# A change to a kernel

A Trainium2 kernel in Tile for eight cores. Each change is traced through the code before it is run; then its result is given, and at the end why.

## The inputs

From the reference program:

~~~python
kernel_name = 'mk_prb_d2_jaxref_r8_cee307'
~~~

The reference program's inputs, by name, type and shape, before any split over the cores:

~~~text
L0_attn_x: bfloat16 [8, 512, 128]
L0_attn_W_DKV: bfloat16 [128, 32]
L0_attn_W_UK: bfloat16 [32, 128]
L0_attn_W_UV: bfloat16 [32, 128]
L0_attn_W_UQ: bfloat16 [128, 128]
L0_attn_W_O: bfloat16 [128, 128]
L0_ffn_w_gate: bfloat16 [352, 128]
L0_ffn_w_up: bfloat16 [352, 128]
L0_ffn_w_down: bfloat16 [128, 352]
L1_attn_qkv_w: bfloat16 [384, 128]
L1_attn_qkv_b: bfloat16 [384]
L1_attn_out_w: bfloat16 [128, 128]
L1_attn_out_b: bfloat16 [128]
L1_attn_decay_alpha: bfloat16 [16]
L1_ffn_Wg: bfloat16 [128, 32]
L1_ffn_W1: bfloat16 [32, 128, 128]
L1_ffn_b1: bfloat16 [32, 128]
L1_ffn_W2: bfloat16 [32, 128, 128]
L1_ffn_b2: bfloat16 [32, 128]
~~~

## The kernel

This version passes the check below.

~~~python
import numpy as np
import ml_dtypes
import concourse.bass as bass
from concourse import mybir
F = mybir.ActivationFunctionType
A = mybir.AluOpType
X = mybir.AxisListType.X
E = mybir.EngineType
BF = mybir.dt.bfloat16
F16 = mybir.dt.float16
F32 = mybir.dt.float32
U16 = mybir.dt.uint16
U32 = mybir.dt.uint32
I32 = mybir.dt.int32
BOUND0 = 64.0
BOUND1 = 30.0
def input_shard_spec():
    ax8 = ("core_a", "core_b", "hbm")
    return {"L0_attn_x": (ax8, None, None), "L0_ffn_w_gate": (ax8, None), "L0_ffn_w_up": (ax8, None), "L0_ffn_w_down": (ax8, None)}
def kernel(tc, ins, outs):
    nc = tc.nc
    V, S, G, T = nc.vector, nc.scalar, nc.gpsimd, nc.tensor
    ISQ = float(1.0 / np.sqrt(8.0))
    p = np.arange(128)
    bf = ml_dtypes.bfloat16
    c_id = nc.inline_tensor(np.eye(128).astype(np.float16), name="c_id")
    cb_np = np.zeros((128, 400), np.float32)
    cb_np[:, 0:128] = np.eye(128)
    cb_np[:, 128:256] = np.where(p[:, None] > p[None, :], -30000.0, 0.0)
    cb_np[:, 256:272] = p[:, None] // 8 == np.arange(16)[None, :]
    cb_np[:, 272:400] = 1.0
    c_cb = nc.inline_tensor(cb_np.astype(bf), name="c_cb")
    misc = np.zeros((128, 96), np.float32)
    for j in range(4):
        misc[:, j] = p // 8 % 4 == j
    misc[:, 4] = -p
    misc[:, 5] = -(128 - p)
    for d in (1, 2, 3):
        misc[:, 5 + d] = -(128 * d - p)
        misc[:, 8 + d] = -(p + 128 * (d - 1))
    misc[:, 12:16] = -0.5
    misc[:, 16:48] = np.arange(32)[None, :]
    misc[:, 48:64] = 1.0
    misc[:, 64:80] = p[:, None] // 8 == np.arange(16)[None, :]
    c_misc = nc.inline_tensor(misc, name="c_misc")
    c_dist = nc.inline_tensor(np.abs(p[:, None] - p[None, :]).astype(np.float32), name="c_dist")
    qi = p[:, None, None] + 128 * np.arange(4)[None, :, None]
    ki = np.arange(512)[None, None, :]
    c_mask4 = nc.inline_tensor(np.where(ki > qi, -1e30, 0.0).astype(np.float32), name="c_mask4")
    c_dist4 = nc.inline_tensor(np.abs(ki - qi).astype(np.float32), name="c_dist4")
    with (
        tc.sbuf_pool(name="cst", bufs=1) as cst,
        tc.sbuf_pool(name="wk", bufs=2) as wk,
        tc.sbuf_pool(name="wk1", bufs=1) as wk1,
        tc.sbuf_pool(name="pp", bufs=4) as pp,
        tc.sbuf_pool(name="pP", bufs=6) as pP,
        tc.psum_pool(name="psS", bufs=2) as psS,
        tc.psum_pool(name="psC", bufs=1) as psC,
        tc.psum_pool(name="psM", bufs=3) as psM,
        tc.tile_pool(name="dr", bufs=1, space=bass.MemoryType.DRAM) as dr,
    ):
        def ct(shape, dt, name):
            return cst.tile(shape, dt, name=name)
        def mm(shape, dt=F32):
            return psM.tile(shape, dt, name="mm", tag="mm")
        def load(dst, src, eng=None):
            (eng or nc.sync).dma_start(out=dst, in_=src)
        def sload(dst, src):
            nc.scalar.dma_start(out=dst, in_=src)
        nhalf = ct([128, 4], F32, "nhalf")
        x = ct([128, 4, 128], BF, "x")
        abc = ct([128, 16], BF, "abc")
        ident = ct([128, 128], F16, "ident")
        wgu = ct([88, 128], BF, "wgu")
        wdn = ct([16, 352], BF, "wdn")
        wdkv = ct([128, 32], BF, "wdkv")
        wuq = ct([128, 128], BF, "wuq")
        wukv = ct([32, 2, 128], BF, "wukv")
        ms = ct([128, 96], F32, "ms")
        cb = ct([128, 400], BF, "cb")
        dist = ct([128, 128], F32, "dist")
        wo = ct([128, 128], BF, "wo")
        qkvw = ct([128, 3, 128], BF, "qkvw")
        qkb = ct([128, 2], BF, "qkb")
        vb = ct([128, 128], BF, "vb")
        outw = ct([128, 128], BF, "outw")
        outb = ct([128, 128], BF, "outb")
        wg = ct([128, 32], BF, "wg")
        b2 = ct([32, 128], BF, "b2")
        b1p = ct([128, 128], BF, "b1p")
        w1 = ct([128, 32, 128], BF, "w1")
        w2 = ct([128, 32, 128], BF, "w2")
        dum = ct([1, 1], F32, "dum")
        load(x[:], ins["L0_attn_x"][0].rearrange("(n p) d -> p n d", p=128))
        sload(abc[:], ins["L1_attn_decay_alpha"][None, :].to_broadcast([128, 16]))
        load(cb[:], c_cb[:, :])
        sload(dist[:], c_dist[:, :])
        load(wdkv[:], ins["L0_attn_W_DKV"][:, :])
        load(wukv[:, 0], ins["L0_attn_W_UK"][:, :])
        load(wukv[:, 1], ins["L0_attn_W_UV"][:, :])
        load(ident[:], c_id[:, :])
        load(wgu[0:44], ins["L0_ffn_w_gate"][:, :])
        load(wgu[44:88], ins["L0_ffn_w_up"][:, :])
        load(wdn[:], ins["L0_ffn_w_down"][:, :])
        load(wuq[:], ins["L0_attn_W_UQ"][:, :])
        load(ms[:], c_misc[:, :])
        load(wo[:], ins["L0_attn_W_O"][:, :])
        load(qkvw[:], ins["L1_attn_qkv_w"].rearrange("(t o) i -> o t i", o=128))
        load(outb[:], ins["L1_attn_out_b"][None, :].to_broadcast([128, 128]))
        load(qkb[:], ins["L1_attn_qkv_b"][0:256].rearrange("(t o) -> o t", o=128))
        load(vb[:], ins["L1_attn_qkv_b"][256:384][None, :].to_broadcast([128, 128]))
        load(outw[:], ins["L1_attn_out_w"][:, :])
        load(wg[:], ins["L1_ffn_Wg"][:, :])
        load(b2[:], ins["L1_ffn_b2"][:, :])
        V.memset(b1p[:], 0.0)
        load(b1p[0:32], ins["L1_ffn_b1"][:, :])
        for i in range(4):
            load(w1[:, 8 * i:8 * i + 8], ins["L1_ffn_W1"][8 * i:8 * i + 8].rearrange("e d h -> d e h"))
        for i in range(4):
            load(w2[:, 8 * i:8 * i + 8], ins["L1_ffn_W2"][8 * i:8 * i + 8].rearrange("e h d -> h e d"))
        identb, neg, hsel, one_b = cb[:, 0:128], cb[:, 128:256], cb[:, 256:272], cb[0:16, 272:400]
        def layernorm_stats(src, n, name):
            st = wk.tile([128, n, 6], F32, name=name + "st")
            mv = wk.tile([128, n, 2], F32, name=name + "mv")
            for i in range(n):
                V.bn_stats(out=st[:, i], in_=src(i))
            for i in range(n):
                V.bn_aggr(out=mv[:, i], in_=st[:, i])
            rs = wk.tile([128, n], F32, name=name + "rs")
            G.tensor_scalar(out=rs[:], in0=mv[:, :, 1], scalar1=1e-5, scalar2=1.0, op0=A.add, op1=A.mult)
            G.tensor_tensor(out=rs[:], in0=rs[:], in1=nhalf[:, 0:n], op=A.pow)
            return mv, rs
        def guard(qf_, kT_, bound, tag, nm):
            mx2 = wk.tile([16, 2], F32, name="gm" + tag)
            sqs = []
            for t, src in ((0, qf_), (1, kT_)):
                sq = wk.tile([128, 512], BF, name="sq")
                V.tensor_tensor(out=sq[:], in0=src[:], in1=src[:], op=A.mult)
                ph_ = mm([16, 512])
                T.matmul(ph_[:], hsel, sq[:], start=True, stop=True)
                sqs.append(ph_)
            for t in range(2):
                V.tensor_reduce(out=mx2[:, t:t + 1], in_=sqs[t][:], axis=X, op=A.max)
            fl = wk.tile([16, 1], BF, name="gf" + tag)
            V.tensor_scalar(out=fl[:], in0=mx2[:, 0:1], scalar1=mx2[:, 1:2], scalar2=bound * abs(bound), op0=A.mult, op1=A.is_gt)
            pf = mm([128, 1])
            T.matmul(pf[:], one_b, fl[:], start=True, stop=True)
            ok = ct([128, 1], F32, "ok" + tag)
            V.tensor_scalar(out=ok[:], in0=pf[:], scalar1=0.5, scalar2=None, op0=A.is_lt)
            mcols = ms[:, 0:4] if nm == 4 else ms[:, 64:80]
            mko = ct([128, nm], F32, "mko" + tag)
            V.tensor_scalar(out=mko[:], in0=mcols, scalar1=ok[:, 0:1], scalar2=None, op0=A.mult)
            bad = ct([1, 1], I32, "bad" + tag)
            V.tensor_scalar(out=bad[:], in0=ok[0:1], scalar1=0.5, scalar2=None, op0=A.is_lt)
            return ok, bad, mko
        def ctx_T(cxr, src, ok=None):
            ctn = wk.tile([128, 16, 8], F16, name="ctn")
            if ok is None:
                V.tensor_tensor(out=ctn[:], in0=src, in1=cxr.unsqueeze(2).to_broadcast([128, 16, 8]), op=A.mult)
            else:
                V.scalar_tensor_tensor(out=ctn[:], in0=src, scalar=ok, in1=cxr.unsqueeze(2).to_broadcast([128, 16, 8]),
                                       op0=A.mult, op1=A.mult)
            pt = mm([128, 128], F16)
            T.transpose(pt[:], ctn[:].rearrange("p h d -> p (h d)"), ident[:])
            cT_ = wk.tile([128, 128], F16, name="ctxT")
            V.tensor_copy(cT_[:], pt[:])
            return cT_
        def safe_attention(bad, q_, k_, v_of, bias4, coef, wo_, res):
            rv = nc.values_load(bad[:], min_val=0, max_val=1, skip_runtime_bounds_check_because="0/1 flag")
            with tc.If(rv > 0):
                with tc.For_i(0, 4, 1) as qb:
                    qs = bass.ds(qb * 128, 128)
                    bt = wk1.tile([128, 512], F32, name="sbias")
                    load(bt[:], bias4[:, bass.ds(qb, 1)].rearrange("p o k -> p (o k)"))
                    cx = psC.tile([128, 16, 9], F32, name="cx", tag="cx")
                    for h in range(16):
                        r = slice(32 * (h // 4), 32 * (h // 4) + 32)
                        q1 = wk1.tile([128, 128], F16, name="sq1")
                        V.tensor_scalar(out=q1[r], in0=q_[r, qs], scalar1=ms[r, h % 4:h % 4 + 1], scalar2=None, op0=A.mult)
                        ps = psS.tile([128, 512], F32, name="s", tag="s")
                        T.matmul(ps[:], q1[r], k_[r], start=True, stop=True)
                        sc = wk1.tile([128, 512], F32, name="ssc")
                        V.scalar_tensor_tensor(out=sc[:], in0=bt[:], scalar=coef(h), in1=ps[:], op0=A.mult, op1=A.add)
                        m_ = wk1.tile([128, 1], F32, name="sm")
                        V.tensor_reduce(out=m_[:], in_=sc[:], axis=X, op=A.max)
                        V.tensor_scalar(out=m_[:], in0=m_[:], scalar1=-1.0, scalar2=None, op0=A.mult)
                        P = wk1.tile([128, 512], F16, name="sP")
                        S.activation(P[:], sc[:], F.Exp, bias=m_[:, 0:1])
                        pt = mm([128, 4, 128], F16)
                        for kb in range(4):
                            T.transpose(pt[:, kb], P[:, 128 * kb:128 * kb + 128], ident[:])
                        PT = wk1.tile([128, 4, 128], F16, name="sPT")
                        V.tensor_copy(PT[:], pt[:])
                        for kb in range(4):
                            T.matmul(cx[:, h], PT[:, kb], v_of(kb, h), start=h == 0 and kb == 0, stop=h == 15 and kb == 3, skip_group_check=True)
                    rc = wk1.tile([128, 16], F32, name="rc")
                    V.reciprocal(out=rc[:], in_=cx[:, :, 8])
                    cT_ = ctx_T(rc[:], cx[:, :, 0:8])
                    acc = mm([128, 128])
                    T.matmul(acc[:], cT_[:], wo_, start=True, stop=True)
                    rv_ = res[:, bass.ds(qb, 1)].rearrange("p o d -> p (o d)")
                    V.tensor_tensor(out=rv_, in0=acc[:], in1=rv_, op=A.add)
        def qstats(nat, P, n, nb, tag, pre=1.0, tie=False, wp=None):
            wp = wp or wk1
            am = wp.tile([P, n, nb], F32, name="am" + tag)
            V.tensor_reduce(out=am[:], in_=nat, axis=X, op=A.max, apply_absolute_value=True)
            sc = wp.tile([P, n, nb], F32, name="sc" + tag)
            V.tensor_scalar(out=sc[:], in0=am[:], scalar1=pre / 6.0, scalar2=1e-12, op0=A.mult, op1=A.max)
            r = wp.tile([P, n, nb], F32, name="r" + tag)
            V.tensor_scalar(out=r[:], in0=sc[:], scalar1=(1.0 + 2.0 ** -22 if tie else 1.0) / pre, scalar2=None, op0=A.mult)
            sh = wp.tile([P, n, nb], F16, name="sh" + tag)
            V.tensor_copy(sh[:], sc[:])
            V.reciprocal(out=r[:], in_=r[:])
            return r, sh
        def qscale(src, st, P, n, nb, tag, f32=True, tt=None, wp=None):
            wp = wp or wk1
            xs = wp.tile([P, n, 16, nb], F32 if f32 else F16, name="xs" + tag)
            (tt or V).tensor_tensor(out=xs[:], in0=src, in1=st[0][:].unsqueeze(2).to_broadcast([P, n, 16, nb]), op=A.mult)
            return xs
        def qround(xs, st, P, n, nb, out, tag, f32=True, tt=None, wp=None):
            wp = wp or wk1
            tt = tt or V
            D_, I_, M_, C_ = (F32, I32, 0x7F800000, 1.5 * 2.0 ** 22) if f32 else (F16, U16, 0x7C00, 768.0)
            e = wp.tile([P, n, 16, nb], D_, name="e" + tag)
            V.tensor_scalar(out=e[:].bitcast(I_), in0=xs[:].bitcast(I_), scalar1=M_, scalar2=None, op0=A.bitwise_and)
            V.tensor_scalar(out=e[:], in0=e[:], scalar1=1.0, scalar2=C_, op0=A.max, op1=A.mult)
            tt.tensor_tensor(out=xs[:], in0=xs[:], in1=e[:], op=A.add)
            tt.tensor_tensor(out=xs[:], in0=xs[:], in1=e[:], op=A.subtract)
            tt.tensor_tensor(out=out, in0=xs[:], in1=st[1][:].unsqueeze(2).to_broadcast([P, n, 16, nb]), op=A.mult)
        CH = ((0, 128), (128, 128), (256, 96))
        x1 = ct([128, 4, 128], F32, "x1")
        x1b = ct([128, 4, 128], F32, "x1b")
        xr = ct([128, 4, 128], F32, "xr")
        va = ct([128, 4, 16, 9], F16, "va")
        va1 = ct([128, 4, 16, 9], F32, "va1")
        qm = ct([128, 16, 512], F16, "qm")
        kT = ct([128, 512], F16, "kT")
        qf = ct([128, 512], F16, "qf")
        minew = ct([128, 136], F16, "minew")
        everyw = ct([128, 8, 136], F16, "everyw")
        xqT = ct([128, 512], F16, "xqT")
        dtab = ct([128, 16, 128], BF, "dtab")
        tab = ct([128, 8, 16], F32, "tab")
        al = ct([128, 16], F32, "al")
        nal = ct([128, 16], F32, "nal")
        targ = ct([128, 8, 16], F32, "targ")
        ax = ct([128, 16], F32, "ax")
        def attn0(qb, cx=None, part=slice(None)):
            first = cx is None
            if first:
                cx = psC.tile([128, 16, 9], F32, name="cx", tag="cx")
            units = [(kb, gp) for kb in range(qb, -1, -1) for gp in range(2)]
            for kb, gp in units[part]:
                ps = psS.tile([128, 2, 4, 128], F32, name="s", tag="s")
                for gi in range(2):
                    g = 2 * gp + gi
                    r = slice(32 * g, 32 * g + 32)
                    T.matmul(ps[:, gi], kT[r, 128 * kb:128 * kb + 128], qm[r, 0:4, 128 * qb:128 * qb + 128], start=True, stop=True)
                P = pP.tile([128, 2, 4, 128], BF, name="P", tag="P")
                S.activation(P[:], ps[:], F.Exp)
                if kb == qb:
                    G.affine_select(out=P[:], in_=P[:], pattern=[[0, 2], [0, 4], [1, 128]], compare_op=A.is_ge, fill=0.0, base=0, channel_multiplier=-1)
                for gi in range(2):
                    for j in range(4):
                        h = 4 * (2 * gp + gi) + j
                        T.matmul(cx[:, h], P[:, gi, j], va[:, kb, h], start=first, stop=(kb, gp, gi, j) == (0, 1, 1, 3), skip_group_check=True)
                        first = False
            return cx
        hh2 = {}
        def ffn_gate(i):
            if i % 2 == 0:
                hh2[0] = wk.tile([128, 2, 16, 22], F32, name="hh")
            pg = mm([128, 22, 16])
            T.matmul(pg[:].rearrange("p b j -> p (b j)"), xqT[:, 128 * i:128 * i + 128], everyw[:, :, 0:44], start=True, stop=True)
            pu = mm([128, 22, 16])
            T.matmul(pu[:].rearrange("p b j -> p (b j)"), xqT[:, 128 * i:128 * i + 128], everyw[:, :, 44:88], start=True, stop=True)
            th = wk.tile([128, 22, 16], F32, name="th")
            S.activation(th[:], pg[:], F.Tanh, scale=0.5)
            return hh2[0], th, pg, pu
        def ffn_h(i, g_):
            hh, th, pg, pu = g_
            h1 = wk.tile([128, 22, 16], F32, name="h1")
            V.scalar_tensor_tensor(out=h1[:], in0=th[:], scalar=1.0, in1=pg[:], op0=A.add, op1=A.mult)
            V.tensor_tensor(out=hh[:, i % 2].rearrange("p j b -> p b j"), in0=h1[:], in1=pu[:], op=A.mult)
        def ffn_quant(hh):
            hq = wk.tile([128, 2, 16, 22], F16, name="hq")
            st = qstats(hh[:].rearrange("p n j b -> p n b j"), 128, 2, 22, "h", pre=0.5, wp=wk)
            xs = qscale(hh[:], st, 128, 2, 22, "h", f32=False, wp=wk)
            qround(xs, st, 128, 2, 22, hq[:], "h", f32=False, wp=wk)
            return hq
        def ffn_hT(hq):
            res = []
            for k_ in range(2):
                hf = hq[:, k_].rearrange("p j b -> p (j b)")
                pt = mm([128, 3, 128], F16)
                for c, (o, w) in enumerate(CH):
                    T.transpose(pt[0:w, c], hf[:, o:o + w], ident[:])
                hT = pp.tile([128, 3, 128], F16, name="hT", tag="hT")
                V.tensor_copy(hT[:, 0:2], pt[:, 0:2])
                V.tensor_copy(hT[0:96, 2], pt[0:96, 2])
                res.append(hT)
            return res
        def out0(i, cx, _):
            rc = wk.tile([128, 16], F32, name="rc")
            V.reciprocal(out=rc[:], in_=cx[:, :, 8])
            cT_ = ctx_T(rc[:], cx[:, :, 0:8], ok0[:, 0:1])
            return cT_
        def x1_of(i, cT_, hT):
            acc = mm([128, 128])
            for c, (o, w) in enumerate(CH):
                T.matmul(acc[:], hT[0:w, c], everyw[0:w, :, 88 + 16 * c:104 + 16 * c], start=c == 0, stop=False)
            T.matmul(acc[:], cT_[:], wo[:], start=False, stop=True)
            V.tensor_tensor(out=x1[:, i], in0=acc[:], in1=xr[:, i], op=A.add)
            G.tensor_tensor(out=x1b[:, i], in0=x1[:, i], in1=outb[:], op=A.add)
        xn2T = ct([128, 512], F16, "xn2T")
        def ln2_stats(i0):
            return layernorm_stats(lambda i: x1[:, i0 + i], 2, "l1")
        def ln2_apply(i0, mr):
            for k_ in range(2):
                i = i0 + k_
                xn2 = wk.tile([128, 128], F16, name="xn2")
                V.tensor_scalar(out=xn2[:], in0=x1[:, i], scalar1=mr[0][:, k_, 0:1], scalar2=mr[1][:, k_:k_ + 1], op0=A.subtract, op1=A.mult)
                pt = mm([128, 128], F16)
                T.transpose(pt[:], xn2[:], ident[:])
                V.tensor_copy(xn2T[:, 128 * i:128 * i + 128], pt[:])
        hg = ct([128, 4, 32, 128], BF, "hg")
        def moe1(i):
            for e8 in range(4):
                ph = psS.tile([128, 2, 4, 128], F32, name="s", tag="s")
                for gi in range(2):
                    e0 = 8 * e8 + 4 * gi
                    for k_ in range(4):
                        T.matmul(ph[:, gi, k_], w1[:, e0 + k_], xn2T[:, 128 * i:128 * i + 128], start=k_ == 0, stop=False, skip_group_check=True)
                    T.matmul(ph[:, gi], b1p[:], identb[:, e0:e0 + 4].unsqueeze(2).to_broadcast([128, 4, 128]), start=False, stop=True, skip_group_check=True)
                S.activation(hg[:, i, 8 * e8:8 * e8 + 8].rearrange("p (a b) t -> p a b t", a=2), ph[:], F.Gelu)
        wqkvT = ct([128, 3, 128], BF, "wqkvT")
        outwT = ct([128, 128], BF, "outwT")
        with tc.manual_schedule(engines={E.Activation, E.DVE, E.Pool}):
            G.memset(nhalf[:], -0.5)
            G.memset(va[:], 1.0)
            G.memset(va1[:], 1.0)
            V.memset(dum[:], 0.0)
            V.memset(minew[:, 88:136], 0.0)
            S.activation(dum[:], dum[:], F.Exp)
            S.activation(ax[:], abc[:], F.Abs)
            S.activation(ax[:], ax[:], F.Exp, scale=-1.0)
            S.activation(ax[:], ax[:], F.Ln, bias=1.0)
            mv, rs = layernorm_stats(lambda i: x[:, i], 4, "l0")
            pw = mm([32, 128], BF)
            T.transpose(pw[:], wdkv[:], identb)
            wdT_ = wk1.tile([32, 128], BF, name="wdT_")
            V.tensor_copy(wdT_[:], pw[:])
            pw2 = mm([128, 256])
            T.matmul(pw2[:], wdT_[:], wukv[:].rearrange("p a b -> p (a b)"), start=True, stop=True)
            wkv = wk1.tile([128, 256], F16, name="wkv")
            V.tensor_copy(wkv[:], pw2[:])
            V.scalar_tensor_tensor(out=al[:], in0=abc[:], scalar=0.0, in1=ax[:], op0=A.max, op1=A.add)
            V.tensor_scalar(out=nal[:], in0=al[:], scalar1=-1.0, scalar2=None, op0=A.mult)
            xn = wk1.tile([128, 4, 128], F16, name="xn")
            xnT = wk1.tile([128, 512], F16, name="xnT")
            pt = mm([128, 512], F16)
            for i in range(4):
                V.tensor_scalar(out=xn[:, i], in0=x[:, i], scalar1=mv[:, i, 0:1], scalar2=rs[:, i:i + 1], op0=A.subtract, op1=A.mult)
                T.transpose(pt[:, 128 * i:128 * i + 128], xn[:, i], ident[:])
            for h in range(8):
                S.activation(dtab[:, h], dist[:], F.Exp, scale=nal[:, h:h + 1])
            wgn = wgu[:].rearrange("p (n b j) -> p n b j", n=1, j=16)
            stg = qstats(wgn, 88, 1, 8, "wg", tie=True)
            V.tensor_copy(xnT[:], pt[:])
            xsg = qscale(wgn.rearrange("p n b j -> p n j b"), stg, 88, 1, 8, "wg", tt=G)
            pk = mm([128, 512])
            T.matmul(pk[:], wkv[:, 0:128], xnT[:], start=True, stop=True)
            S.copy(kT[:], pk[:])
            pq = mm([128, 512])
            T.matmul(pq[:], wuq[:], xnT[:], start=True, stop=True)
            wdnn = wdn[:].rearrange("p (n b j) -> p n b j", n=1, j=16)
            std = qstats(wdnn, 16, 1, 22, "wd", tie=True)
            xsd = qscale(wdnn.rearrange("p n b j -> p n j b"), std, 16, 1, 22, "wd", tt=G)
            V.tensor_scalar(out=qf[:], in0=pq[:], scalar1=ISQ, scalar2=None, op0=A.mult)
            pv = mm([128, 4, 128])
            for i in range(4):
                T.matmul(pv[:, i], xnT[:, 128 * i:128 * i + 128], wkv[:, 128:256], start=True, stop=True)
            S.copy(va[:, :, :, 0:8], pv[:].rearrange("p n (h d) -> p n h d", d=8))
            ok0, bad0, mko0 = guard(qf, kT, BOUND0, "0", 4)
            for h in range(8, 16):
                S.activation(dtab[:, h], dist[:], F.Exp, scale=nal[:, h:h + 1])
            for j in range(4):
                V.tensor_scalar(out=qm[:, j], in0=qf[:], scalar1=mko0[:, j:j + 1], scalar2=None, op0=A.mult)
            G.tensor_copy(xr[:], x[:])
            safe_attention(bad0, qf, kT, lambda kb, h: va[:, kb, h], c_mask4, lambda h: ms[:, 48:49], wo[:], xr)
            cx0 = attn0(0)
            wgq = wk1.tile([88, 1, 16, 8], F16, name="wgq")
            qround(xsg, stg, 88, 1, 8, wgq[:], "wg", tt=G)
            wdq = wk1.tile([16, 1, 16, 22], F16, name="wdq")
            qround(xsd, std, 16, 1, 22, wdq[:], "wd", tt=G)
            xnf = wk1.tile([128, 4, 16, 8], F32, name="xnf")
            for i in range(4):
                V.tensor_scalar(out=xnf[:, i].rearrange("p j b -> p b j"), in0=x[:, i].rearrange("p (b j) -> p b j", j=16),
                                scalar1=mv[:, i, 0:1], scalar2=rs[:, i:i + 1], op0=A.subtract, op1=A.mult)
            xq = wk1.tile([128, 4, 16, 8], F16, name="xq")
            stx = qstats(xnf[:].rearrange("p n j b -> p n b j"), 128, 4, 8, "x")
            xsx = qscale(xnf[:], stx, 128, 4, 8, "x")
            cx1 = attn0(1)
            pw = mm([128, 88], F16)
            T.transpose(pw[:], wgq[:, 0].rearrange("p j b -> p (j b)"), ident[0:88, 0:88])
            pw1 = mm([128, 48], F16)
            for c, (o, w) in enumerate(CH):
                T.transpose(pw1[0:w, 16 * c:16 * c + 16], wdq[:, 0].rearrange("p j b -> p (j b)")[:, o:o + w], ident[0:16, 0:16])
            V.tensor_copy(minew[:, 0:88], pw[:])
            V.tensor_copy(minew[:, 88:120], pw1[:, 0:32])
            V.tensor_copy(minew[0:96, 120:136], pw1[0:96, 32:48])
            with tc.collective(replica_groups=[list(range(8))], shared_outs=[everyw[:]], sems=1) as cc:
                (recv,) = cc.sems
                cc.remote_dma_broadcast_einops(everyw[:], minew[:], remote_sem=recv, repeat="R p f -> S p R f")
                cc.wait_inc(recv, 16, acquire=[everyw[:]])
            qround(xsx, stx, 128, 4, 8, xq[:], "x")
            c0 = out0(0, cx0, None)
            pt2 = mm([128, 512], F16)
            for i in range(4):
                T.transpose(pt2[:, 128 * i:128 * i + 128], xq[:, i].rearrange("p j b -> p (j b)"), ident[:])
            V.tensor_copy(xqT[:], pt2[:])
            g0 = ffn_gate(0)
            ffn_h(0, g0)
            g1 = ffn_gate(1)
            ffn_h(1, g1)
            c1 = out0(1, cx1, None)
            cx2 = attn0(2)
            hq = ffn_quant(g0[0])
            hTa, hTb = ffn_hT(hq)
            x1_of(0, c0, hTa)
            x1_of(1, c1, hTb)
            mr = ln2_stats(0)
            c2 = out0(2, cx2, None)
            ln2_apply(0, mr)
            cx3 = attn0(3, None, slice(0, 4))
            g2 = ffn_gate(2)
            ffn_h(2, g2)
            g3 = ffn_gate(3)
            ffn_h(3, g3)
            cx3 = attn0(3, cx3, slice(4, 8))
            V.tensor_tensor(out=targ[:], in0=ms[:, 4:12].unsqueeze(2).to_broadcast([128, 8, 16]),
                            in1=al[:].unsqueeze(1).to_broadcast([128, 8, 16]), op=A.mult)
            S.activation(tab[:], targ[:], F.Exp)
            hq = ffn_quant(g2[0])
            c3 = out0(3, cx3, None)
            hTc, hTd = ffn_hT(hq)
            x1_of(2, c2, hTc)
            x1_of(3, c3, hTd)
            mr = ln2_stats(2)
            pw = mm([128, 3, 128], BF)
            for t in range(3):
                T.transpose(pw[:, t], qkvw[:, t], identb)
            V.tensor_copy(wqkvT[:], pw[:])
            pw = mm([128, 128], BF)
            T.transpose(pw[:], outw[:], identb)
            V.tensor_copy(outwT[:], pw[:])
            ln2_apply(2, mr)
            moe1(0)
            moe1(1)
            pq = mm([128, 512])
            T.matmul(pq[:], wqkvT[:, 0], xn2T[:], start=True, stop=True)
            qf1 = ct([128, 512], F16, "qf1")
            qkbf = ct([128, 2], F32, "qkbf")
            V.tensor_copy(qkbf[:], qkb[:])
            V.tensor_scalar(out=qf1[:], in0=pq[:], scalar1=qkbf[:, 0:1], scalar2=ISQ, op0=A.add, op1=A.mult)
            pk = mm([128, 512])
            T.matmul(pk[:], wqkvT[:, 1], xn2T[:], start=True, stop=True)
            kT1 = ct([128, 512], F16, "kT1")
            V.tensor_scalar(out=kT1[:], in0=pk[:], scalar1=qkbf[:, 1:2], scalar2=None, op0=A.add)
            pl = mm([128, 4, 32])
            for i in range(4):
                T.matmul(pl[:, i], xn2T[:, 128 * i:128 * i + 128], wg[:], start=True, stop=True)
            lg = ct([128, 4, 32], F32, "lg")
            V.tensor_copy(lg[:], pl[:])
            mx = ct([128, 4, 8], F32, "mx")
            ix = ct([128, 4, 8], U32, "ix")
            for i in range(4):
                V.max(out=mx[:, i], in_=lg[:, i])
                V.max_index(out=ix[:, i], in_max=mx[:, i], in_values=lg[:, i])
            ixf = ct([128, 4, 2], F32, "ixf")
            V.tensor_copy(ixf[:], ix[:, :, 0:2])
            ld = ct([128, 4, 33], F32, "ld")
            V.tensor_tensor(out=ld[:, :, 0:32], in0=lg[:], in1=mx[:, :, 0:1].to_broadcast([128, 4, 32]), op=A.subtract)
            V.tensor_tensor(out=ld[:, :, 32:33], in0=mx[:, :, 1:2], in1=mx[:, :, 0:1], op=A.subtract)
            S.activation(ld[:], ld[:], F.Tanh, scale=0.5)
            den = ct([128, 4, 33], F32, "den")
            V.tensor_scalar(out=den[:], in0=ld[:], scalar1=-1.0, scalar2=1.0, op0=A.mult, op1=A.add)
            V.reciprocal(out=den[:], in_=den[:])
            V.scalar_tensor_tensor(out=ld[:], in0=ld[:], scalar=1.0, in1=den[:], op0=A.add, op1=A.mult)
            zz = ct([128, 4], F32, "zz")
            V.tensor_reduce(out=zz[:], in_=ld[:, :, 0:32], axis=X, op=A.add)
            V.reciprocal(out=zz[:], in_=zz[:])
            pd = ct([128, 4], F32, "pd")
            V.tensor_scalar(out=pd[:], in0=ld[:, :, 32], scalar1=-0.5, scalar2=0.5, op0=A.mult, op1=A.add)
            V.tensor_tensor(out=pd[:], in0=pd[:], in1=zz[:], op=A.mult)
            moe1(2)
            S.activation(pd[:], pd[:], F.Tanh)
            wt = ct([128, 2, 4], F32, "wt")
            V.tensor_scalar(out=wt[:, 0], in0=pd[:], scalar1=0.5, scalar2=0.5, op0=A.mult, op1=A.add)
            V.tensor_scalar(out=wt[:, 1], in0=pd[:], scalar1=-0.5, scalar2=0.5, op0=A.mult, op1=A.add)
            cw = ct([128, 4, 32], F32, "cw")
            cw2 = ct([128, 4, 32], F32, "cw2")
            cwh = ct([128, 4, 32], F16, "cwh")
            io = ms[:, 16:48].unsqueeze(1).to_broadcast([128, 4, 32])
            for k_, dst in ((0, cw), (1, cw2)):
                V.tensor_tensor(out=dst[:], in0=io, in1=ixf[:, :, k_:k_ + 1].to_broadcast([128, 4, 32]), op=A.is_equal)
                V.tensor_tensor(out=dst[:], in0=dst[:], in1=wt[:, k_].unsqueeze(2).to_broadcast([128, 4, 32]), op=A.mult)
            V.tensor_tensor(out=cwh[:], in0=cw[:], in1=cw2[:], op=A.add)
            pcw = mm([32, 512], F16)
            for i in range(4):
                T.transpose(pcw[:, 128 * i:128 * i + 128], cwh[:, i], ident[:])
            cwT = ct([32, 512], BF, "cwT")
            V.tensor_copy(cwT[:], pcw[:])
            dcw = dr.tile([4, 32, 128], BF, name="dcw")
            load(dcw[:, :, :].rearrange("i e t -> e i t"), cwT[:].rearrange("e (i t) -> e i t", i=4))
            crep = []
            for i in range(4):
                cr = wk.tile([128, 32, 128], BF, name="crep")
                for hf_ in range(2):
                    load(cr[:, 16 * hf_:16 * hf_ + 16], dcw[i, 16 * hf_:16 * hf_ + 16, :].unsqueeze(0).to_broadcast([128, 16, 128]))
                crep.append(cr)
            ok1, bad1, mko1 = guard(qf1, kT1, BOUND1, "1", 16)
            for h in range(16):
                (G if h in (6, 7, 14, 15) else V).tensor_scalar(out=qm[:, h], in0=qf1[:], scalar1=mko1[:, h:h + 1], scalar2=1.0, op0=A.mult, op1=A.mult)
            pv = mm([128, 4, 128])
            for i in range(4):
                T.matmul(pv[:, i], xn2T[:, 128 * i:128 * i + 128], wqkvT[:, 2], start=True, stop=True)
            V.tensor_tensor(out=va1[:, :, :, 0:8], in0=pv[:].rearrange("p n (h d) -> p n h d", d=8),
                            in1=vb[:].rearrange("p (h d) -> p h d", d=8).unsqueeze(1).to_broadcast([128, 4, 16, 8]), op=A.add)
            vd = ct([128, 4, 4, 16, 9], BF, "vd")
            for qb in range(4):
                for kb in range(4):
                    if qb == kb:
                        G.tensor_copy(vd[:, kb, qb], va1[:, kb])
                    else:
                        ti = 2 + (qb - kb) - 1 if qb > kb else 5 + (kb - qb) - 1
                        G.tensor_tensor(out=vd[:, kb, qb], in0=va1[:, kb], in1=tab[:, ti].unsqueeze(2).to_broadcast([128, 16, 9]), op=A.mult)
            moe1(3)
            safe_attention(bad1, qf1, kT1, lambda kb, h: vd[:, kb, kb, h], c_dist4, lambda h: nal[:, h:h + 1], outwT[:], x1b)
            accm = mm([128, 4, 128])
            for i in range(4):
                T.matmul(accm[:, i], cwT[:, 128 * i:128 * i + 128], b2[:], start=i == 0, stop=False, skip_group_check=True)
            def hs(i):
                for e8 in range(4):
                    V.tensor_tensor(out=hg[:, i, 8 * e8:8 * e8 + 8], in0=hg[:, i, 8 * e8:8 * e8 + 8], in1=crep[i][:, 8 * e8:8 * e8 + 8], op=A.mult)
            def w2mm(i):
                for e in range(32):
                    T.matmul(accm[:, i], hg[:, i, e], w2[:, e], start=False, stop=e == 31 and i == 3, skip_group_check=True)
            def attn1(qb):
                cx = psC.tile([128, 3, 16, 9], F32, name="cx", tag="cx")
                order = [qb] + [kb for kb in range(4) if kb != qb]
                first = True
                for n_, kb in enumerate(order):
                    for gp in range(2):
                        ps = psS.tile([128, 2, 4, 128], F32, name="s", tag="s")
                        for gi in range(2):
                            g = 2 * gp + gi
                            T.matmul(ps[:, gi], kT1[:, 128 * kb:128 * kb + 128], qm[:, 4 * g:4 * g + 4, 128 * qb:128 * qb + 128], start=True, stop=True)
                        P = pP.tile([128, 2, 4, 128], BF, name="P", tag="P")
                        S.activation(P[:], ps[:], F.Exp)
                        if kb == qb:
                            V.tensor_tensor(out=P[:], in0=P[:], in1=dtab[:, 8 * gp:8 * gp + 8].rearrange("p (a b) q -> p a b q", a=2), op=A.mult)
                        side = 0 if kb < qb else (1 if kb > qb else 2)
                        for gi in range(2):
                            for j in range(4):
                                h = 4 * (2 * gp + gi) + j
                                T.matmul(cx[:, side, h], P[:, gi, j], vd[:, kb, qb, h], start=first,
                                         stop=(n_, gp, gi, j) == (3, 1, 1, 3), skip_group_check=True)
                                first = False
                return cx
            fin = ct([128, 4, 128], BF, "fin")
            def out1(qb, cx):
                tot = wk.tile([128, 16, 9], F32, name="tot")
                t2 = wk.tile([128, 16, 9], F32, name="t2")
                if qb > 0:
                    V.tensor_tensor(out=t2[:], in0=cx[:, 0], in1=tab[:, 0].unsqueeze(2).to_broadcast([128, 16, 9]), op=A.mult)
                    V.tensor_tensor(out=tot[:], in0=cx[:, 2], in1=t2[:], op=A.add)
                if qb < 3:
                    t3 = wk.tile([128, 16, 9], F32, name="t3")
                    V.tensor_tensor(out=t3[:], in0=cx[:, 1], in1=tab[:, 1].unsqueeze(2).to_broadcast([128, 16, 9]), op=A.mult)
                    V.tensor_tensor(out=tot[:], in0=(tot[:] if qb > 0 else cx[:, 2]), in1=t3[:], op=A.add)
                rc = wk.tile([128, 16], F32, name="rc")
                V.reciprocal(out=rc[:], in_=tot[:, :, 8])
                cT_ = ctx_T(rc[:], tot[:, :, 0:8], ok1[:, 0:1])
                acc = mm([128, 128])
                T.matmul(acc[:], cT_[:], outwT[:], start=True, stop=True)
                w2mm(qb)
                V.tensor_tensor(out=x1b[:, qb], in0=accm[:, qb], in1=x1b[:, qb], op=A.add)
                V.tensor_tensor(out=fin[:, qb], in0=acc[:], in1=x1b[:, qb], op=A.add)
            every = ct([128, 4, 8, 128], BF, "every")
            def send(i):
                with tc.collective(replica_groups=[list(range(8))], shared_outs=[every[:, i]], sems=1) as cc:
                    (recv,) = cc.sems
                    cc.remote_dma_broadcast_einops(every[:, i], fin[:, i], remote_sem=recv, repeat="R p f -> S p R f")
                    cc.wait_inc(recv, 16, acquire=[every[:, i]])
                for hf_ in range(2):
                    (nc.scalar if i == 3 and hf_ else nc.sync).dma_start(out=outs[0][4 * hf_:4 * hf_ + 4, 128 * i:128 * i + 128, :].rearrange("r p d -> p r d"), in_=every[:, i, 4 * hf_:4 * hf_ + 4])
            for qb in range(4):
                hs(qb)
                cx = attn1(qb)
                out1(qb, cx)
                send(qb)
~~~

## The check

Each version is built for the chip and then run in the instruction-level simulator with its race detector on. The run must end, and the outputs must be finite and agree with the reference within bounds. A version can fail by a data race, a semaphore race, a deadlock, NaN or inf, wrong values, a read of memory that it has not written, or a refusal by the build. The simulator fills memory that was never written with NaN and refuses most reads of bytes that still belong to an earlier tile. Tile gives a tile its slot at its first write; tiles of one tag take their slots in the order in which the code first writes them, while other ready work may be reordered; a deadlock over slots is found when the kernel is built.

## Change 1, to the kernel above

~~~diff
--- before.py
+++ after.py
@@ -87,10 +87,11 @@
         outb = ct([128, 128], BF, "outb")
         wg = ct([128, 32], BF, "wg")
         b2 = ct([32, 128], BF, "b2")
-        b1p = ct([128, 128], BF, "b1p")
         w1 = ct([128, 32, 128], BF, "w1")
         w2 = ct([128, 32, 128], BF, "w2")
         dum = ct([1, 1], F32, "dum")
+        hg = ct([128, 4, 32, 128], BF, "hg")
+        w1h = w1[:].bitcast(F16)
         load(x[:], ins["L0_attn_x"][0].rearrange("(n p) d -> p n d", p=128))
         sload(abc[:], ins["L1_attn_decay_alpha"][None, :].to_broadcast([128, 16]))
         load(cb[:], c_cb[:, :])
@@ -112,10 +113,12 @@
         load(outw[:], ins["L1_attn_out_w"][:, :])
         load(wg[:], ins["L1_ffn_Wg"][:, :])
         load(b2[:], ins["L1_ffn_b2"][:, :])
-        V.memset(b1p[:], 0.0)
-        load(b1p[0:32], ins["L1_ffn_b1"][:, :])
         for i in range(4):
-            load(w1[:, 8 * i:8 * i + 8], ins["L1_ffn_W1"][8 * i:8 * i + 8].rearrange("e d h -> d e h"))
+            load(w1[0:127, 8 * i:8 * i + 8], ins["L1_ffn_W1"][8 * i:8 * i + 8, 0:127].rearrange("e d h -> d e h"))
+        load(w1[127:128], ins["L1_ffn_b1"][:, :].rearrange("(o e) h -> o e h", o=1))
+        V.memset(hg[:, 0], 0.0)
+        for i in range(2):
+            load(hg[0:127, 0, 16 * i:16 * i + 16], ins["L1_ffn_W1"][16 * i:16 * i + 16, 127:128].rearrange("e o h -> o e h").to_broadcast([127, 16, 128]))
         for i in range(4):
             load(w2[:, 8 * i:8 * i + 8], ins["L1_ffn_W2"][8 * i:8 * i + 8].rearrange("e h d -> h e d"))
         identb, neg, hsel, one_b = cb[:, 0:128], cb[:, 128:256], cb[:, 256:272], cb[0:16, 272:400]
@@ -130,7 +133,7 @@
             G.tensor_scalar(out=rs[:], in0=mv[:, :, 1], scalar1=1e-5, scalar2=1.0, op0=A.add, op1=A.mult)
             G.tensor_tensor(out=rs[:], in0=rs[:], in1=nhalf[:, 0:n], op=A.pow)
             return mv, rs
-        def guard(qf_, kT_, bound, tag, nm):
+        def guard(qf_, kT_, bound, tag, nm, fill=lambda: None):
             mx2 = wk.tile([16, 2], F32, name="gm" + tag)
             sqs = []
             for t, src in ((0, qf_), (1, kT_)):
@@ -139,6 +142,7 @@
                 ph_ = mm([16, 512])
                 T.matmul(ph_[:], hsel, sq[:], start=True, stop=True)
                 sqs.append(ph_)
+            fill()
             for t in range(2):
                 V.tensor_reduce(out=mx2[:, t:t + 1], in_=sqs[t][:], axis=X, op=A.max)
             fl = wk.tile([16, 1], BF, name="gf" + tag)
@@ -162,7 +166,7 @@
                                        op0=A.mult, op1=A.mult)
             pt = mm([128, 128], F16)
             T.transpose(pt[:], ctn[:].rearrange("p h d -> p (h d)"), ident[:])
-            cT_ = wk.tile([128, 128], F16, name="ctxT")
+            cT_ = pp.tile([128, 128], F16, name="ctxT")
             V.tensor_copy(cT_[:], pt[:])
             return cT_
         def safe_attention(bad, q_, k_, v_of, bias4, coef, wo_, res):
@@ -217,13 +221,15 @@
             xs = wp.tile([P, n, 16, nb], F32 if f32 else F16, name="xs" + tag)
             (tt or V).tensor_tensor(out=xs[:], in0=src, in1=st[0][:].unsqueeze(2).to_broadcast([P, n, 16, nb]), op=A.mult)
             return xs
-        def qround(xs, st, P, n, nb, out, tag, f32=True, tt=None, wp=None):
+        def qexp(xs, P, n, nb, tag, f32=True, wp=None):
             wp = wp or wk1
-            tt = tt or V
             D_, I_, M_, C_ = (F32, I32, 0x7F800000, 1.5 * 2.0 ** 22) if f32 else (F16, U16, 0x7C00, 768.0)
             e = wp.tile([P, n, 16, nb], D_, name="e" + tag)
             V.tensor_scalar(out=e[:].bitcast(I_), in0=xs[:].bitcast(I_), scalar1=M_, scalar2=None, op0=A.bitwise_and)
             V.tensor_scalar(out=e[:], in0=e[:], scalar1=1.0, scalar2=C_, op0=A.max, op1=A.mult)
+            return e
+        def qround(xs, e, st, P, n, nb, out, tt=None):
+            tt = tt or V
             tt.tensor_tensor(out=xs[:], in0=xs[:], in1=e[:], op=A.add)
             tt.tensor_tensor(out=xs[:], in0=xs[:], in1=e[:], op=A.subtract)
             tt.tensor_tensor(out=out, in0=xs[:], in1=st[1][:].unsqueeze(2).to_broadcast([P, n, 16, nb]), op=A.mult)
@@ -286,7 +292,7 @@
             hq = wk.tile([128, 2, 16, 22], F16, name="hq")
             st = qstats(hh[:].rearrange("p n j b -> p n b j"), 128, 2, 22, "h", pre=0.5, wp=wk)
             xs = qscale(hh[:], st, 128, 2, 22, "h", f32=False, wp=wk)
-            qround(xs, st, 128, 2, 22, hq[:], "h", f32=False, wp=wk)
+            qround(xs, qexp(xs, 128, 2, 22, "h", f32=False, wp=wk), st, 128, 2, 22, hq[:])
             return hq
         def ffn_hT(hq):
             res = []
@@ -315,23 +321,30 @@
         xn2T = ct([128, 512], F16, "xn2T")
         def ln2_stats(i0):
             return layernorm_stats(lambda i: x1[:, i0 + i], 2, "l1")
+        xnm = ct([128, 512], F16, "xnm")
+        xnr = ct([128, 4, 128], F16, "xnr")
         def ln2_apply(i0, mr):
+            xs_ = []
             for k_ in range(2):
                 i = i0 + k_
+                V.tensor_scalar(out=xnr[:, i, 0:127], in0=x1[:, i, 0:127], scalar1=mr[0][:, k_, 0:1], scalar2=mr[1][:, k_:k_ + 1], op0=A.subtract, op1=A.mult)
                 xn2 = wk.tile([128, 128], F16, name="xn2")
                 V.tensor_scalar(out=xn2[:], in0=x1[:, i], scalar1=mr[0][:, k_, 0:1], scalar2=mr[1][:, k_:k_ + 1], op0=A.subtract, op1=A.mult)
-                pt = mm([128, 128], F16)
-                T.transpose(pt[:], xn2[:], ident[:])
-                V.tensor_copy(xn2T[:, 128 * i:128 * i + 128], pt[:])
-        hg = ct([128, 4, 32, 128], BF, "hg")
+                xs_.append(xn2)
+            pt = mm([128, 2, 2, 128], F16)
+            for k_ in range(2):
+                T.transpose(pt[:, 0, k_], xnr[:, i0 + k_], ident[:])
+            for k_ in range(2):
+                T.transpose(pt[:, 1, k_], xs_[k_][:], ident[:])
+            V.tensor_copy(xnm[:, 128 * i0:128 * i0 + 256], pt[:, 0].rearrange("p a b -> p (a b)"))
+            V.tensor_copy(xn2T[:, 128 * i0:128 * i0 + 256], pt[:, 1].rearrange("p a b -> p (a b)"))
         def moe1(i):
             for e8 in range(4):
                 ph = psS.tile([128, 2, 4, 128], F32, name="s", tag="s")
                 for gi in range(2):
                     e0 = 8 * e8 + 4 * gi
                     for k_ in range(4):
-                        T.matmul(ph[:, gi, k_], w1[:, e0 + k_], xn2T[:, 128 * i:128 * i + 128], start=k_ == 0, stop=False, skip_group_check=True)
-                    T.matmul(ph[:, gi], b1p[:], identb[:, e0:e0 + 4].unsqueeze(2).to_broadcast([128, 4, 128]), start=False, stop=True, skip_group_check=True)
+                        T.matmul(ph[:, gi, k_], w1h[:, e0 + k_], xnm[:, 128 * i:128 * i + 128], start=k_ == 0, stop=k_ == 3, skip_group_check=True)
                 S.activation(hg[:, i, 8 * e8:8 * e8 + 8].rearrange("p (a b) t -> p a b t", a=2), ph[:], F.Gelu)
         wqkvT = ct([128, 3, 128], BF, "wqkvT")
         outwT = ct([128, 128], BF, "outwT")
@@ -341,6 +354,7 @@
             G.memset(va1[:], 1.0)
             V.memset(dum[:], 0.0)
             V.memset(minew[:, 88:136], 0.0)
+            G.memset(xnr[:, :, 127:128], 1.0)
             S.activation(dum[:], dum[:], F.Exp)
             S.activation(ax[:], abc[:], F.Abs)
             S.activation(ax[:], ax[:], F.Exp, scale=-1.0)
@@ -381,7 +395,15 @@
             for i in range(4):
                 T.matmul(pv[:, i], xnT[:, 128 * i:128 * i + 128], wkv[:, 128:256], start=True, stop=True)
             S.copy(va[:, :, :, 0:8], pv[:].rearrange("p n (h d) -> p n h d", d=8))
-            ok0, bad0, mko0 = guard(qf, kT, BOUND0, "0", 4)
+            wexp = {}
+            def wfill():
+                wexp["g"] = qexp(xsg, 88, 1, 8, "wg")
+                wexp["d"] = qexp(xsd, 16, 1, 22, "wd")
+            ok0, bad0, mko0 = guard(qf, kT, BOUND0, "0", 4, wfill)
+            wgq = wk1.tile([88, 1, 16, 8], F16, name="wgq")
+            qround(xsg, wexp["g"], stg, 88, 1, 8, wgq[:], tt=G)
+            wdq = wk1.tile([16, 1, 16, 22], F16, name="wdq")
+            qround(xsd, wexp["d"], std, 16, 1, 22, wdq[:], tt=G)
             for h in range(8, 16):
                 S.activation(dtab[:, h], dist[:], F.Exp, scale=nal[:, h:h + 1])
             for j in range(4):
@@ -389,10 +411,6 @@
             G.tensor_copy(xr[:], x[:])
             safe_attention(bad0, qf, kT, lambda kb, h: va[:, kb, h], c_mask4, lambda h: ms[:, 48:49], wo[:], xr)
             cx0 = attn0(0)
-            wgq = wk1.tile([88, 1, 16, 8], F16, name="wgq")
-            qround(xsg, stg, 88, 1, 8, wgq[:], "wg", tt=G)
-            wdq = wk1.tile([16, 1, 16, 22], F16, name="wdq")
-            qround(xsd, std, 16, 1, 22, wdq[:], "wd", tt=G)
             xnf = wk1.tile([128, 4, 16, 8], F32, name="xnf")
             for i in range(4):
                 V.tensor_scalar(out=xnf[:, i].rearrange("p j b -> p b j"), in0=x[:, i].rearrange("p (b j) -> p b j", j=16),
@@ -413,37 +431,48 @@
                 (recv,) = cc.sems
                 cc.remote_dma_broadcast_einops(everyw[:], minew[:], remote_sem=recv, repeat="R p f -> S p R f")
                 cc.wait_inc(recv, 16, acquire=[everyw[:]])
-            qround(xsx, stx, 128, 4, 8, xq[:], "x")
+            qround(xsx, qexp(xsx, 128, 4, 8, "x"), stx, 128, 4, 8, xq[:])
+            pt2 = mm([128, 512], F16)
+            for i in range(4):
+                T.transpose(pt2[:, 128 * i:128 * i + 128], xq[:, i].rearrange("p j b -> p (j b)"), ident[:])
             c0 = out0(0, cx0, None)
-            pt2 = mm([128, 512], F16)
-            for i in range(4):
-                T.transpose(pt2[:, 128 * i:128 * i + 128], xq[:, i].rearrange("p j b -> p (j b)"), ident[:])
             V.tensor_copy(xqT[:], pt2[:])
+            def w1fix(c):
+                G.tensor_tensor(out=w1h[:, 4 * c:4 * c + 4], in0=w1[:, 4 * c:4 * c + 4], in1=hg[:, 0, 4 * c:4 * c + 4], op=A.subtract)
+            w1fix(0)
+            w1fix(1)
             g0 = ffn_gate(0)
             ffn_h(0, g0)
+            cx2 = attn0(2, None, slice(0, 1))
             g1 = ffn_gate(1)
             ffn_h(1, g1)
+            cx2 = attn0(2, cx2, slice(1, 2))
+            g2 = ffn_gate(2)
+            ffn_h(2, g2)
             c1 = out0(1, cx1, None)
-            cx2 = attn0(2)
+            w1fix(2)
+            w1fix(3)
+            cx2 = attn0(2, cx2, slice(2, 4))
+            g3 = ffn_gate(3)
+            ffn_h(3, g3)
+            cx2 = attn0(2, cx2, slice(4, 6))
             hq = ffn_quant(g0[0])
+            c2 = out0(2, cx2, None)
             hTa, hTb = ffn_hT(hq)
+            cx3 = attn0(3, None, slice(0, 4))
+            hq = ffn_quant(g2[0])
             x1_of(0, c0, hTa)
             x1_of(1, c1, hTb)
             mr = ln2_stats(0)
-            c2 = out0(2, cx2, None)
-            ln2_apply(0, mr)
-            cx3 = attn0(3, None, slice(0, 4))
-            g2 = ffn_gate(2)
-            ffn_h(2, g2)
-            g3 = ffn_gate(3)
-            ffn_h(3, g3)
             cx3 = attn0(3, cx3, slice(4, 8))
+            for c in range(4, 8):
+                w1fix(c)
             V.tensor_tensor(out=targ[:], in0=ms[:, 4:12].unsqueeze(2).to_broadcast([128, 8, 16]),
                             in1=al[:].unsqueeze(1).to_broadcast([128, 8, 16]), op=A.mult)
             S.activation(tab[:], targ[:], F.Exp)
-            hq = ffn_quant(g2[0])
+            hTc, hTd = ffn_hT(hq)
+            ln2_apply(0, mr)
             c3 = out0(3, cx3, None)
-            hTc, hTd = ffn_hT(hq)
             x1_of(2, c2, hTc)
             x1_of(3, c3, hTd)
             mr = ln2_stats(2)
@@ -467,6 +496,23 @@
             T.matmul(pk[:], wqkvT[:, 1], xn2T[:], start=True, stop=True)
             kT1 = ct([128, 512], F16, "kT1")
             V.tensor_scalar(out=kT1[:], in0=pk[:], scalar1=qkbf[:, 1:2], scalar2=None, op0=A.add)
+            ok1, bad1, mko1 = guard(qf1, kT1, BOUND1, "1", 16)
+            for h in range(16):
+                (G if h in (6, 7, 14, 15) else V).tensor_scalar(out=qm[:, h], in0=qf1[:], scalar1=mko1[:, h:h + 1], scalar2=1.0, op0=A.mult, op1=A.mult)
+            pv = mm([128, 4, 128])
+            for i in range(4):
+                T.matmul(pv[:, i], xn2T[:, 128 * i:128 * i + 128], wqkvT[:, 2], start=True, stop=True)
+            V.tensor_tensor(out=va1[:, :, :, 0:8], in0=pv[:].rearrange("p n (h d) -> p n h d", d=8),
+                            in1=vb[:].rearrange("p (h d) -> p h d", d=8).unsqueeze(1).to_broadcast([128, 4, 16, 8]), op=A.add)
+            vd = ct([128, 4, 4, 16, 9], BF, "vd")
+            for qb in range(4):
+                for kb in range(4):
+                    if qb == kb:
+                        G.tensor_copy(vd[:, kb, qb], va1[:, kb])
+                    else:
+                        ti = 2 + (qb - kb) - 1 if qb > kb else 5 + (kb - qb) - 1
+                        G.tensor_tensor(out=vd[:, kb, qb], in0=va1[:, kb], in1=tab[:, ti].unsqueeze(2).to_broadcast([128, 16, 9]), op=A.mult)
+            moe1(2)
             pl = mm([128, 4, 32])
             for i in range(4):
                 T.matmul(pl[:, i], xn2T[:, 128 * i:128 * i + 128], wg[:], start=True, stop=True)
@@ -493,7 +539,6 @@
             pd = ct([128, 4], F32, "pd")
             V.tensor_scalar(out=pd[:], in0=ld[:, :, 32], scalar1=-0.5, scalar2=0.5, op0=A.mult, op1=A.add)
             V.tensor_tensor(out=pd[:], in0=pd[:], in1=zz[:], op=A.mult)
-            moe1(2)
             S.activation(pd[:], pd[:], F.Tanh)
             wt = ct([128, 2, 4], F32, "wt")
             V.tensor_scalar(out=wt[:, 0], in0=pd[:], scalar1=0.5, scalar2=0.5, op0=A.mult, op1=A.add)
@@ -519,22 +564,6 @@
                 for hf_ in range(2):
                     load(cr[:, 16 * hf_:16 * hf_ + 16], dcw[i, 16 * hf_:16 * hf_ + 16, :].unsqueeze(0).to_broadcast([128, 16, 128]))
                 crep.append(cr)
-            ok1, bad1, mko1 = guard(qf1, kT1, BOUND1, "1", 16)
-            for h in range(16):
-                (G if h in (6, 7, 14, 15) else V).tensor_scalar(out=qm[:, h], in0=qf1[:], scalar1=mko1[:, h:h + 1], scalar2=1.0, op0=A.mult, op1=A.mult)
-            pv = mm([128, 4, 128])
-            for i in range(4):
-                T.matmul(pv[:, i], xn2T[:, 128 * i:128 * i + 128], wqkvT[:, 2], start=True, stop=True)
-            V.tensor_tensor(out=va1[:, :, :, 0:8], in0=pv[:].rearrange("p n (h d) -> p n h d", d=8),
-                            in1=vb[:].rearrange("p (h d) -> p h d", d=8).unsqueeze(1).to_broadcast([128, 4, 16, 8]), op=A.add)
-            vd = ct([128, 4, 4, 16, 9], BF, "vd")
-            for qb in range(4):
-                for kb in range(4):
-                    if qb == kb:
-                        G.tensor_copy(vd[:, kb, qb], va1[:, kb])
-                    else:
-                        ti = 2 + (qb - kb) - 1 if qb > kb else 5 + (kb - qb) - 1
-                        G.tensor_tensor(out=vd[:, kb, qb], in0=va1[:, kb], in1=tab[:, ti].unsqueeze(2).to_broadcast([128, 16, 9]), op=A.mult)
             moe1(3)
             safe_attention(bad1, qf1, kT1, lambda kb, h: vd[:, kb, kb, h], c_dist4, lambda h: nal[:, h:h + 1], outwT[:], x1b)
             accm = mm([128, 4, 128])
~~~

### Trace

1. Hunks in order.
 - Tiles: `b1p` is dropped, `hg` is allocated earlier, and `w1h = w1[:].bitcast(F16)` views the bytes of `w1`.
 - Loads: `w1` rows 0..126 come from W1 and row 127 from b1. `hg[:, 0]` is zeroed, then rows 0..126 receive W1's row 127.
 - `guard` gains `fill`, `ctxT` moves from `wk` (2) to `pp` (4), and `qround` is split into `qexp` and `qround`.
 - `ln2_apply` adds `xnr` and `xnm` and one packed `mm` tile. `moe1` uses `w1h`/`xnm` with no bias matmul.
 - Weight rounding moves up to `guard` 0, and `w1fix` runs on Pool.
 - The attn0/ffn order is interleaved. Guard 1, `qm`, `va1` and `vd` move ahead of `moe1(2)` and the router.

2. Is the new algebra right? `w1fix` makes row d into W1[d] − W1[127] for d < 127, and row 127 into b1 − 0. `xnr` holds the normalised values in columns 0..126 and 1.0 in column 127. A layernorm row sums to zero, since `scalar1=mr[0][:, k_, 0:1]` subtracts the mean and no gain or shift is applied before the matmul. So xn[127] = −Σ xn[d], and Σ(W1[d] − W1[127])·xn[d] + b1 equals the old W1ᵀxn + b1. fp16 has more mantissa than bf16, so the stored difference is no coarser than the weights. The rounding of `xnr` is now multiplied by a difference of weights, perhaps 1.4 times larger noise, and the result goes to bf16 anyway. The values hold.

3. Who writes every byte that `w1fix` reads? Chunk c covers experts 4c..4c+3. Calls c = 0,1, then 2,3, then `range(4, 8)` cover 0..31, each once. `w1` rows 0..126 come from four loads of 8 experts, and row 127 from `w1[127:128]` with source [1,32,128]. `hg[:, 0]` is [128,32,128], and `V.memset(hg[:, 0], 0.0)` fills it, row 127 included. The two loads then write rows 0..126 of experts 0..15 and 16..31, sourced as [1,16,128] broadcast to [127,16,128]. Memset before DMA overlaps on one tile, so Tile orders it. A repeated source in DRAM, as here, is legal for a DMA; it is a repeated destination that is warned against.

4. Are the DMAs within limits? The Trainium skill's DMA page gives 127 partitions k = 1 on HWDGE, with at most 65,535 descriptors. A `w1` load has 127·8 = 1016 runs and an `hg` load 127·16 = 2032. They are slow but legal. Loads stay bf16 to bf16, as the former loads into BF tiles were, so no cast appears on the SP queue.

5. Is the in-place Pool write legal? `out=w1h[...]` and `in0=w1[...]` share exact element addresses, both 2 bytes wide and both of unit step, so each element is read before its own slot is replaced. All operands are in SBUF. Readers of `w1h` are the `moe1` matmuls, a later read of the same tile's bytes, and Tile adds that dependency. Could `moe1(0)` overwrite `hg[:, 0]` before `w1fix` reads it? Its Gelu writes `hg[:, 0, 0:8]`, the same tile, so the write waits on the read. Its matmuls also need `w1h` fixed.

6. PSUM bits in `moe1`: `ph[:, gi]` is 4·128 fp32 = 2048 B, one bank. k_=0 with start clears the bank's bits and writes columns 0..127; k_=1..3 find clear bits and overwrite their own columns. Nothing accumulates any more, and `stop=k_ == 3` ends it. The two operands are both F16, so they match.

7. `ln2_apply`: `mm([128, 2, 2, 128], F16)` is 1024 B, within a bank. Each transpose writes 128 contiguous fp16, pairs aligned. Transposes overwrite their own columns only; clearing bits leaves data. `xnr[:, i]` is complete: `G.memset(xnr[:, :, 127:128], 1.0)` plus V's 0:127. Two `xn2` live, two slots. The i0=0 call fills columns 0..255 of `xnm`, i0=2 fills 256..511.

8. Slots of `cx` (one). `attn0(2, None, slice(0, 1))` opens cx2 before `out0(1, cx1, None)`. Does anything before that read depend on cx2? DVE must pass `ffn_h(1)` and `ffn_h(2)`, whose Tanh follow the Exps of cx2 units 0 and 1 on ACT. Those Exps need psS and P slots, not cx2. P slots: attn0(0) used 2, attn0(1) 4, attn0(2) units 0 and 1 reuse the first two, which cx0's matmuls release without waiting on DVE. PE is not in `manual_schedule`, so gate matmuls may be placed ahead of the blocked cx2 matmuls. The chain c0 → cx1 matmuls → c1 → cx2 closes without a cycle.

9. Continue: units 2..3 of cx2 come after c1; then `g3`, units 4..5, then c2. Slices 0:1, 1:2, 2:4, 4:6 cover the six units, with start only on the first. cx3 opens after c2 in DVE order. Slices 0:4 and 4:8 cover eight. On Pool, `w1fix` before the affine selects waits only on loads and the memset of `hg[:, 0]`.

10. Other tags. `hh`: gate 0 and gate 2 allocate, two slots; `g0[0]` is kept by tuple, so quantising after gate 2 reads the right tile. `ctxT`: c0, c1, c2 are live before `x1_of(0)`, and the four slots of `pp` hold them. `hT` has four for hTa..hTd. `mm`: pt2, then the pt of `out0`, two of three; pg/pu pairs are freed by `ffn_h`.

11. Guard 0 with `wfill`: ph_ 0 and 1 are held while V does `qexp`, which needs `xsg`/`xsd` from earlier Pool work; `pf` takes the third slot. `wexp` is filled before Pool's `qround` is coded. Argument orders match the new signatures.

12. Moved guard 1: it needs `qf1`, `kT1`, both above it. Overwriting `qm` waits on attn0(3)'s score matmuls, finished before c3. `vd` needs `tab`, written before `ln2_apply(0)`. `pv` and then `pl` rotate with readers close by.

13. Space grows by xnm 1024 + xnr 1024 + 512 for ctxT − 256 for b1p; `hg` only moves. Small.

14. No fault was found. The riskiest access is the in-place bf16-to-fp16 rewrite of `w1` against `hg[:, 0]`, closed by the memset and loads of step 3 and the one-tile dependencies of step 5. What remains is slot order under reordering of PE. A pass is forecast.

Verdict before the run: it passes the check (chance of passing: 84 in 100).

### Result

The version passed the check.

## Why change 1 passed

A near version deadlocked:

~~~text
concourse.bass_interp.DeadlockException: Deadlock detected!
Tile ctxT_1012 (needed by I-1013, InstTensorCopy from kernel.py::170) is waiting for a slot of tag 'ctxT' (without tag= or offset=, a tile's tag is its name) of pool 'wk' (bufs=2); all of that tag's slots are held by ctxT_854, ctxT_923.
If the tiles on a line above must be live at the same time, raise bufs= for their tag or give some of them another tag.
Core 0, ins I-1019, InstTensorCopy from kernel.py::305 deadlocked waiting for instruction I-1013, InstTensorCopy from kernel.py::170 to start in instruction I-1019
[cut]
~~~

From that version to this one:

~~~diff
--- before.py
+++ after.py
@@ -167,5 +167,5 @@
             pt = mm([128, 128], F16)
             T.transpose(pt[:], ctn[:].rearrange("p h d -> p (h d)"), ident[:])
-            cT_ = wk.tile([128, 128], F16, name="ctxT")
+            cT_ = pp.tile([128, 128], F16, name="ctxT")
             V.tensor_copy(cT_[:], pt[:])
             return cT_
~~~

The tightest place is the life of the `ctxT` tiles. `c0 = out0(0, cx0, None)`, `c1 = out0(1, cx1, None)` and now also `c2 = out0(2, cx2, None)` are written before `x1_of(0, c0, hTa)`, whose matmul is the last reader of the first tile. Three tiles live at once need three slots. `cT_ = pp.tile([128, 128], F16, name="ctxT")` gives four, as `pp` has `bufs=4`; the tag differs from `hT`, so those tiles take none of them.

The near version drew the tile from `wk`, `bufs=2`. Its message says ctxT_1012 waits while ctxT_854 and ctxT_923 hold both slots, likely c2 against c0 and c1. The blocked writer is I-1013, likely `V.tensor_copy(cT_[:], pt[:])`. DVE keeps code order under `manual_schedule`, so the copy I-1019, likely an `hT` copy in `ffn_hT`, waits behind it. Without `hTa`, `x1_of(0, c0, hTa)` cannot run and c0 is never released: a cycle. The rule comes from the message and the code.

Before the change two slots sufficed, because `x1_of(0, c0, hTa)` and `x1_of(1, c1, hTb)` stood ahead of `c2`.

The trace in hindsight. Step 10 decided it: it counts c0, c1 and c2 live before `x1_of(0)` and closes that with the four slots of `pp`. It does not follow what two slots would do, and step 14 names the `w1` rewrite as the riskiest access, while the near run shows the slot count was. The recounts agree: 1016 and 2032 runs, 2048 B per `ph` bank, 1024 B for the packed transpose tile. Step 2's "perhaps 1.4 times" is a guess. Step 8 rests on PE matmuls being placed ahead of blocked ones. The pass settles that doubt about slots, and the values for this input; it settles nothing about a chip.

To carry over. When a change moves a producer ahead of the readers of earlier tiles of its tag, count the tiles live at once against `bufs`, and check whether the reader that frees a slot needs an instruction queued behind the blocked write on an engine held in code order.
